# A change to a kernel

A Trainium2 kernel in raw Bass. Each change is traced through the code before it is run; then its result is given, and at the end why.

## The inputs

From the reference program:

~~~python
kernel_name = 'mk_metaformer_d1_conv_nhwc256_r4_1f0901'
~~~

The reference program's inputs, by name, type and shape:

~~~text
x: float32 [1, 128, 32, 64]
L0_conv_protein_pair: float32 [1, 128, 128, 64]
L0_conv_compound_pair: float32 [1, 32, 32, 64]
L0_conv_z_mask: float32 [1, 128, 32, 1]
L0_conv_ln_w: float32 [64]
L0_conv_ln_b: float32 [64]
L0_conv_lnc_w: float32 [32]
L0_conv_lnc_b: float32 [32]
L0_conv_g1_w: float32 [32, 64]
L0_conv_g1_b: float32 [32]
L0_conv_g2_w: float32 [32, 64]
L0_conv_g2_b: float32 [32]
L0_conv_l1_w: float32 [32, 64]
L0_conv_l1_b: float32 [32]
L0_conv_l2_w: float32 [32, 64]
L0_conv_l2_b: float32 [32]
L0_conv_eg_w: float32 [64, 64]
L0_conv_eg_b: float32 [64]
L0_conv_las_w: float32 [64, 32]
L0_conv_las_b: float32 [64]
L0_ffn_W_gat: float32 [64, 16]
L0_ffn_att_src: float32 [4, 4]
L0_ffn_att_dst: float32 [4, 4]
L0_ffn_b_gat: float32 [16]
L0_ffn_ln_gamma: float32 [16]
L0_ffn_ln_beta: float32 [16]
L0_ffn_W1: float32 [4, 64, 128]
L0_ffn_b1: float32 [4, 128]
L0_ffn_W2: float32 [4, 128, 64]
L0_ffn_b2: float32 [4, 64]
L0_ffn_edge_index: int32 [2, 262144]
~~~

## The kernel

This version passes the check below. Parts that the changes do not touch are left out, as marked.

~~~python
from contextlib import ExitStack
import concourse.bass as bass
from concourse import mybir
from concourse.alu_op_type import AluOpType as ALU
F32 = mybir.dt.float32
BF16 = mybir.dt.bfloat16
I32 = mybir.dt.int32
ACT = mybir.ActivationFunctionType
AX = mybir.AxisListType
P = 128
NC = 32
E = 64
C = 32
NODES = P * NC
LAST = NODES - 1
HEADS, EXPERTS = 4, 4
HF = HEADS * EXPERTS
ROW = HF + 2 * HEADS
HIDDEN = 2 * E
EDGES = 262144
EC = EDGES // P
OWNED = NC * NODES
NONE = -1.0e30
FOLDS = (1024, 512, 256, 128)
TAKES = (16, 24, 32, 48)
LIST = FOLDS[-1] + sum(TAKES)
SLOTS = 176
Y2 = P * 8
TAKE23, TAKE4 = 40, 8
W2 = 2 * P + TAKE23 + TAKE4
RPG = 2
FEATS = 8
RPT = P // FEATS
# ... lines 34 to 41 left out
PAIRS_F = EXPERTS * 4
PARTS = (0, 112, 152, SLOTS)
SOMETIMES = (160, 168)
# ... lines 45 to 54 stand in the diff
    def up(self):
        self.n += 1
        return 1
def build(nc, x, pp, comp, edges, early, late, out,
          force_general=False):
    ctx = ExitStack()
    def sb(name, shape, dt=F32):
        return ctx.enter_context(nc.sbuf_tensor(name, shape, dt))
    def sem(name):
        return ctx.enter_context(nc.semaphore(name))
    node_rows = nc.dram_tensor("node_rows", (NODES, ROW), F32, kind="Internal").ap()
# ... lines 66 to 69 left out
    stage_b = sb("stage_b", [P, EXPERTS * NC * E])
    stage_c = sb("stage_c", [P, 6400])
    def carve(region, dt=F32):
        at = [0]
        def take(*shape):
            n = 1
            for d in shape:
                n *= d
            words = n if dt == F32 or dt == I32 else n // 2
            ap = region[:, at[0]:at[0] + words]
            at[0] += words
            assert at[0] <= region.shape[1]
            if dt != F32:
                ap = ap.bitcast(dt)
            if len(shape) == 1:
                return ap
            names = "abcd"[:len(shape)]
            sizes = {c: d for c, d in zip(names, shape)}
            return ap.rearrange(f"p ({' '.join(names)}) -> p {' '.join(names)}", **sizes)
        return take
# ... lines 90 to 95 left out
    a4 = carve(stage_a, I32)
    gen_dst, gen_src = a4(EC), a4(EC)
    gen_keys, gen_plain = (stage_a[:, n * EC:(n + 1) * EC] for n in (2, 3))
    a5 = carve(stage_a[:, 4 * EC:16384])
# ... lines 100 to 104 left out
    payload = a5(HEADS + HF)
    escore, emax, expo = a5(HEADS), a5(HEADS), a5(2, HEADS)
# ... lines 107 to 117 stand in the diff
    abT = b1_(8, P)
    nb = b1_(NC, C)
    ab2 = nb.rearrange("p j c -> p (j c)").rearrange("p (c k) -> p c k", k=NC)
    yexp = carve(stage_b)(EXPERTS, NC, E)
    edst, esrc = stage_c[:, 0:EC].bitcast(I32), stage_c[:, EC:2 * EC].bitcast(I32)
    gath = carve(stage_c)(SLOTS, ROW)
    c1b_ = carve(stage_c, BF16)
    feats = c1b_(FEATS, LIST)
    turned_feats = c1b_(P // RPT, LIST)
    c1_ = carve(stage_c[:, FEATS * LIST:SLOTS * ROW])
    coll = c1_(Y2)
    keyi = carve(stage_c[:, FEATS * LIST:], I32)(5, LIST)
    clamped = carve(stage_c[:, SLOTS * ROW:6400])(EC)
# ... lines 131 to 137 left out
    ident = sb("ident", [P, P])
# ... lines 139 to 143 left out
    ones_col = sb("ones_col", [P, P])
    iota_j = sb("iota_j", [P, NC])
    iota_i = sb("iota_i", [P, NC], I32)
# ... lines 147 to 153 stand in the diff
    parts = sb("parts", [3, 2, 4 * E], BF16)
    ones_row = sb("ones_row", [3, P], BF16)
    before = sb("before", [P, EXPERTS, EXPERTS])
    bias1 = sb("bias1", [3, 4 * E])
    beta_mean = sb("beta_mean", [P, EXPERTS])
    early_w, late_w = sb("early_w", [P, EARLY_W]), sb("late_w", [P, LATE_W])
    ew, lw = carve(early_w[:, :]), carve(late_w[:, :])
    wT, lasT = ew(3 * E), ew(E)
    bdz, bdp, bdcp = ew(2, 3 * E), ew(2, E), ew(2, E)
# ... lines 163 to 169 stand in the diff
    xr = sb("xr", [P, 4, XT])
    tT = sb("tT", [P, 2, 4, P])
# ... lines 172 to 177 left out
    rows = sb("rows", [P, NC, ROW])
    last_row = sb("last_row", [P, ROW])
# ... lines 180 to 185 stand in the diff
    hp2, hq2, hr, fs = (left[:, 512 * n:512 * (n + 1)] for n in range(4))
    hx, fy = work[:, 0:512], work[:, 512:1024]
    hq3, hx1, fx2 = (work[:, 1024 + 256 * n:1280 + 256 * n] for n in range(3))
    hm, hn = left[:, 0:256], left[:, 256:512]
    hb, hz, fw, fc = (left[:, 512 + 128 * n:640 + 128 * n] for n in range(4))
    CLAMPED_TAKES = ((fc, 40), (fw, 16), (fx2, 24), (fy, 32), (fs, 8))
    cidx = work[:, W3:2 * W3].bitcast(I32)
    cdigit = work[:, 0:W3].bitcast(I32)
    hi16, lo16 = work[:, 2 * W3:5 * W3 // 2].bitcast(BF16), work[:, W3:3 * W3 // 2].bitcast(BF16)
# ... lines 195 to 201 left out
    counts = sb("counts", [P, 5])
# ... lines 203 to 216 left out
    odd_i = sb("odd_i", [P, 1], I32)
    count_i = sb("count_i", [P, 64], I32)
# ... lines 219 to 225 stand in the diff
    count_k = bdc[:, :, :, :].rearrange("p a b c -> p (a b c)").bitcast(BF16).rearrange("p (k c) -> p k c", c=REP)
    tgt_ps = bank[7][:, 0:SLOTS]
    digit_ps = [bank[6 + h][:, 0:W3 // 2] for h in range(2)]
    pair_ps = bank[4][:, 0:P]
    per_key_ps = bank[4][:, P:P + 64]
    vec, act_, pe_, pool_ = sem("vec"), sem("act"), sem("pe"), sem("pool")
    x_in, edges_in, comp_in, params_in = (sem(n) for n in ("x_in", "edges_in", "comp_in", "params_in"))
    pp_in = [sem(f"pp_in{n}") for n in range(P // GT)]
    consts = sem("consts")
    bias_made, bias_copied, weights_scaled = sem("bias_made"), sem("bias_copied"), sem("weights_scaled")
    diagonals_zero = sem("diagonals_zero")
    summed, centered, squared, sumsq, normed = sem("summed"), sem("centered"), sem("squared"), sem("sumsq"), sem("normed")
# ... lines 238 to 244 stand in the diff
    x1_ready, xn_centered, xn_squared, xn_sumsq, xn_std, xn_ready, gat_done, rows_ready, rows_stored, last_in = (
        sem(n) for n in ("x1_ready", "xn_centered", "xn_squared", "xn_sumsq", "xn_std", "xn_ready", "gat_done",
                         "rows_ready", "rows_stored", "last_in"))
    keys_ready, keys_counted, feats_ready, feats_stored, feats_in, shown, keys_taken = (
        sem(n) for n in ("keys_ready", "keys_counted", "feats_ready", "feats_stored", "feats_in", "shown",
# ... lines 250 to 252 left out
        sem(n) for n in ("more_ready", "more_summed", "more_known", "gathered_more", "last_gathered"))
    clamped_parts = sem("clamped_parts")
    numbers, row_weights = sem("numbers"), sem("row_weights")
    missing_ready, missing_summed, flag_ready, idx_ready, tails_ready, head_started = (
        sem(n) for n in ("missing_ready", "missing_summed", "flag_ready", "idx_ready", "tails_ready", "head_started"))
    gathered = [sem(f"gathered{n}") for n in range(len(PARTS) - 1)]
    onehots_ready, hist_used, hist_copied, hist_summed, counting_ready = (
        sem(n) for n in ("onehots_ready", "hist_used", "hist_copied", "hist_summed", "counting_ready"))
# ... lines 261 to 267 stand in the diff
    def v3(ap, inner):
        return ap.rearrange("p (a b) -> p a b", b=inner)
    def wide(ap, n):
        return ap.unsqueeze(2).to_broadcast([ap.shape[0], ap.shape[1], n])
    NX, NCP, NPR, NLAS = NC // 2, 1, P // 8, NC // 8
# ... lines 273 to 285 left out
    EARLY = NX + NCP + 8
# ... lines 287 to 295 left out
    def _(sp):
# ... lines 297 to 318 left out
        with sp.If(sp.value_load(flag[0:1, 0:1], min_val=0, max_val=1) > 0):
# ... lines 320 to 324 left out
            sp.wait_ge(gen_written, 16 * EC)
# ... lines 326 to 328 left out
        for n, (a, b) in enumerate(zip(OUT_PARTS, OUT_PARTS[1:])):
# ... lines 330 to 334 left out
        sp.wait_ge(out_stored, 16 * (len(OUT_PARTS) - 1))
    @block.gpsimd
# ... lines 337 to 343 stand in the diff
        g.dma_start(late_w[:, :], late).then_inc(late_in, 16)
        g.memset(ident[:, :], 0.0).then_inc(pool_, t.up())
        g.memset(ones_col[:, :], 1.0).then_inc(pool_, t.up())
        g.memset(ones_row[:, :], 1.0).then_inc(pool_, t.up())
        g.memset(eps[:, 0:1], 1e-6).then_inc(pool_, t.up())
        g.memset(eps[:, 1:2], 1e-5).then_inc(pool_, t.up())
        g.iota(iota_i[:, :], [[1, NC]], base=0, channel_multiplier=0).then_inc(pool_, t.up())
        g.iota(own_i[:, :], [[0, 1]], base=0, channel_multiplier=SLOTS).then_inc(pool_, t.up())
        g.memset(row_block[:, :], 1.0).then_inc(pool_, t.up())
        g.memset(before[:, :, :], 0.0).then_inc(pool_, t.up())
        pool.wait_ge(pool_, t.n)
        g.affine_select(out=ident[:, :], in_=ident[:, :], compare_op=ALU.not_equal, fill=1.0, base=0,
                        pattern=[[-1, P]], channel_multiplier=1).then_inc(pool_, t.up())
        g.tensor_copy(iota_j[:, :], iota_i[:, :]).then_inc(pool_, t.up())
        g.tensor_copy(own[:, :], own_i[:, :]).then_inc(pool_, t.up())
        for e in range(1, EXPERTS):
            g.memset(before[:, e, 0:e], 1.0).then_inc(pool_, t.up())
        pool.wait_ge(pool_, t.n)
        for sign, base in ((1, 0), (-1, FEATS - 1)):
            g.affine_select(out=row_block[:, :], in_=row_block[:, :], compare_op=ALU.is_ge, fill=0.0, base=base,
                            pattern=[[-sign * FEATS, RPT]], channel_multiplier=sign).then_inc(pool_, t.up())
            pool.wait_ge(pool_, t.n)
        pool.wait_ge(row_weights, 1)
        g.tensor_tensor(owner_w[:, :, :], row_w[:, :].unsqueeze(1).to_broadcast([P, RPT, P]), wide(row_block[:, :], P),
                        ALU.mult).then_inc(pool_, t.up())
        pool.wait_ge(pool_, t.n)
        g.tensor_tensor(same_pair[:, :].rearrange("p (u v) -> p u v", v=2),
                        ident[:, 0:P:2].unsqueeze(2).to_broadcast([P, 64, 2]),
                        ident[:, 1:P:2].unsqueeze(2).to_broadcast([P, 64, 2]), ALU.add).then_inc(pool_, t.up())
        g.iota(count_i[:, :], [[1, 64]], base=FIRST_K, channel_multiplier=0).then_inc(pool_, t.up())
# ... lines 374 to 384 stand in the diff
            part = tiles[:, a:a + m, :]
            g.tensor_scalar(tmean[:, a:a + m], tsum[:, a:a + m], 1.0 / E, None, ALU.mult).then_inc(pool_, t.up())
            pool.wait_ge(pool_, t.n)
            g.tensor_tensor(part, xin[:, a:a + m, :] if a < XT else part, wide(tmean[:, a:a + m], E), ALU.subtract) \
# ... lines 389 to 405 stand in the diff
                        ALU.mult).then_inc(masked_ab, 1)
        g.tensor_tensor(ab[:, :, 0:C], ab[:, :, 0:C], wide(mask[:, :], C), ALU.mult).then_inc(masked_ab, 1)
        g.tensor_tensor(sig[:, :, E:2 * E], sig[:, :, E:2 * E], wide(mask[:, :], E), ALU.mult).then_inc(masked_ab, 1)
        pool.wait_ge(blocks_done, 2)
        g.tensor_copy(count_k, count_i[:, :].unsqueeze(2).to_broadcast([P, 64, REP])).then_inc(counting_ready, 1)
        g.memset(gath[:, SOMETIMES[0]:SLOTS, :], 0.0).then_inc(pool_, t.up())
        pool.wait_ge(pool_, t.n)
        pool.wait_ge(rows_stored, 16)
        for n, (a, b) in enumerate(zip(PARTS, PARTS[1:])):
# ... lines 415 to 468 left out
    def _(act):
        a_ = nc.scalar
        t = Tally(act_)
        def square(n):
# ... lines 473 to 476 left out
            a_.activation(v3(squares[n % 2][:, 0:m * E], E), tiles[:, a:a + m, :], ACT.Square).then_inc(squared, 1)
        def copy_turned(n, dst):
            act.wait_ge(turned, n + 1)
            a_.activation(dst, v3(bank[n % 2][:, :], P), ACT.Copy).then_inc(copied, 1)
        def copy_tile(n):
            if n >= 2:
                act.wait_ge(projected, 4 * (n - 1) if n - 2 < 4 else (NX + NCP if n - 2 == 4 else NX + NCP + n - 6))
            copy_turned(n, tT[:, n % 2])
        def sigmoid(n):
            act.wait_ge(projected, n + 1)
            ps = project_bank(n)
            if n < NX:
                a_.activation(sig[:, x_tiles(n), :], v3(ps[:, 0:6 * E], 3 * E)[:, :, E:3 * E], ACT.Sigmoid) \
                    .then_inc(sigmoided, 1)
            else:
# ... lines 492 to 518 stand in the diff
            else:
                if n in (5, 7):
# ... lines 521 to 529 stand in the diff
            act.wait_ge(bank_read, NX + 1)
            act.wait_ge(diagonals_zero, 1)
            for r in range(4):
                for c4 in range(4):
                    ins = a_.activation(bdc[C * c4:C * (c4 + 1), :, c4, r:NC:4],
                                        cpw[C * r:C * (r + 1), :, c4:C:4].rearrange("k t g -> k g t"), ACT.Copy)
            ins.then_inc(bdc_ready, 1)
        def pair_bank(n):
            sigmoid(n)
            k = n - NX - NCP
# ... lines 540 to 546 left out
        for m in range(SHOWS):
# ... lines 548 to 562 left out
            elif m == AT_TURN_NB + 1:
                act.wait_ge(projected, NX + NCP + NPR)
# ... lines 565 to 567 left out
        a_.activation(nstat[:, 2], nstat[:, 1], ACT.Sqrt, bias=eps[:, 1:2], scale=1.0 / E).then_inc(xn_std, 1)
# ... lines 569 to 572 left out
        def gelu(k):
            act.wait_ge(hidden_done, k + 1)
            if k >= 2:
                act.wait_ge(y_done, k - 1)
# ... lines 577 to 591 stand in the diff
            for what in (carry, wgt):
                a_.activation(what[:, :, a:b], what[:, :, a:b], ACT.Exp).then_inc(exps_done, 1)
# ... lines 594 to 604 stand in the diff
        act.wait_ge(flag_ready, 1)
        with act.If(act.value_load(flag[0:1, 0:1], min_val=0, max_val=1) > 0):
            with act.Fori(0, EC) as step:
                act.wait_ge(gen_exp, step + 1)
                a_.activation(expo, expo, ACT.Exp).then_inc(gen_exped, 1)
        act.wait_ge(fin_wanted, 1)
        a_.activation(fin[:, 0:3], fin[:, 0:3], ACT.Exp).then_inc(fin_done, 1)
        act.wait_ge(fin_wanted, 2)
        a_.activation(nstat[:, 2], nstat[:, 1], ACT.Sqrt, bias=eps[:, 1:2], scale=1.0 / HF).then_inc(fin_done, 1)
        act.wait_ge(fin_wanted, 3)
        a_.activation(fin[:, 3], fin[:, 3], ACT.Exp).then_inc(fin_done, 1)
    @block.tensor
    def _(pe):
        p_ = nc.tensor
# ... lines 619 to 623 left out
        def turn(n, sources):
            if n >= 2:
                pe.wait_ge(copied, n - 1)
            for m, src in enumerate(sources):
                mm = p_.transpose(bank[n % 2][:, P * m:P * (m + 1)], src, ident[:, :])
# ... lines 629 to 632 left out
        def project_x(n, b, m):
            for q in range(2):
                if n + q >= 4:
                    pe.wait_ge(bank_read, n + q - 3)
                p_.matmul(v3(project_bank(n + q)[:, 0:6 * E], 3 * E), ones_row[:, :],
                          zbias[:, 0:3 * E].unsqueeze(1).to_broadcast([3, 2, 3 * E]), start=True, stop=False,
                          skip_group_check=True)
            for h in range(2):
                for q in range(2):
                    half = slice(E * q, E * (q + 1))
                    mm = p_.matmul(project_bank(n + q)[:, 3 * E * h:3 * E * (h + 1)], tT[half, b, m + h, :],
# ... lines 644 to 646 left out
        def project_comp(n, b):
            pe.wait_ge(bank_read, n - 3)
            ps = project_bank(n)
            p_.matmul(v3(ps[:, :], E), ones_row[:, :], cbias[:, :].unsqueeze(1).to_broadcast([3, 8, E]),
                      start=True, stop=False, skip_group_check=True)
            for m in range(4):
                mm = p_.matmul(ps[:, 2 * E * m:2 * E * (m + 1)], tT[:, b, m, :], bdcp.rearrange("p a b -> p (a b)"),
                               start=False, stop=True, skip_group_check=True)
            mm.then_inc(projected, 1)
        def project_protein(n, b):
            pe.wait_ge(bank_read, n - 1)
            ps = bank[2 + n % 2]
            p_.matmul(v3(ps[:, :], E), ones_row[:, :], pbias[:, :].unsqueeze(1).to_broadcast([3, 8, E]),
                      start=True, stop=False, skip_group_check=True)
            for m in range(4):
                mm = p_.matmul(ps[:, 2 * E * m:2 * E * (m + 1)], tT[:, b, m, :], bdp.rearrange("p a b -> p (a b)"),
# ... lines 663 to 688 left out
        def blocks(g):
            ps = bank[6 + g // 4][:, P * (g % 4):P * (g % 4 + 1)]
            p_.matmul(ps, abT[:, g, :], bdc[:, g].rearrange("p c j -> p (c j)"), start=True, stop=False,
                      skip_group_check=True)
            for c in range(4):
                mm = p_.matmul(ps[:, NC * c:NC * (c + 1)], ppc[:, 4 * g + c, :], ab[:, :, 4 * g + c], start=False,
# ... lines 695 to 697 left out
        def project_last(m):
# ... lines 699 to 702 left out
            ps = bank[2 + k % 2]
            p_.matmul(v3(ps[:, :], E), ones_row[:, :], zbias[:, 3 * E:4 * E].unsqueeze(1).to_broadcast([3, 8, E]),
                      start=True, stop=False, skip_group_check=True)
            for h in range(2):
                g = 2 * m + h
                mm = p_.matmul(ps[:, 4 * E * h:4 * E * (h + 1)], tT[:, g // 4, g % 4, :],
                               bdlas.rearrange("p a b -> p (a b)"), start=False, stop=True, skip_group_check=True)
            mm.then_inc(projected, 1)
        for m in range(SHOWS):
# ... lines 712 to 717 left out
            for r in range(RPG):
                row = RPG * m + r
                ps, keys = bank[4 + m % 2][:, LIST * r:LIST * (r + 1)], turned_feats[:, row // RPT, :]
                mm = p_.matmul(ps, owner_w[:, row % RPT, :], keys, start=True, stop=True, skip_group_check=True)
# ... lines 722 to 751 left out
        for u in range(NC // 2):
            mm = p_.matmul(bank[6][:, 2 * HF * u:2 * HF * (u + 1)], xnT[:, u, :], wgat2[:, :, :].rearrange("p q f -> p (q f)"),
                           start=True, stop=True, skip_group_check=True)
        mm.then_inc(gat_done, 1)
        def hidden(k):
# ... lines 757 to 759 left out
            for q in range(2):
                mm = p_.matmul(bank[q][:, :], w1s[E * q:E * (q + 1), e, :],
# ... lines 762 to 781 stand in the diff
            for c in range(PAIRS):
                mm = p_.matmul(pair_ps, high[:, :, c], low[:, :, c], start=(b == 0 and c == 0),
                               stop=(b == OHB - 1 and c == PAIRS - 1))
            mm.then_inc(hist_used, 1)
        pe.wait_ge(bank_read, NX + NCP + NPR + NLAS)
        hidden(0)
        for k in range(PAIRS_F):
# ... lines 789 to 796 stand in the diff
                p_.matmul(bank[5][:, 0:len(SOMETIMES)], ones_col[:, :], more[:, :], start=True, stop=True) \
# ... lines 798 to 804 stand in the diff
        pe.wait_ge(more_known, 1)
        p_.matmul(bank[5][:, 0:1], ones_col[:, :], counts[:, 2:3], start=True, stop=False)
        p_.matmul(bank[5][:, 0:1], ones_col[:, :], counts[:, 4:5], start=False, stop=True).then_inc(missing_summed, 1)
        pe.wait_ge(flag_ready, 1)
        with pe.If(pe.value_load(flag[0:1, 0:1], min_val=0, max_val=1) > 0):
            pe.wait_ge(y_copied, PAIRS_F)
            with pe.Fori(0, EC) as step:
                pe.wait_ge(gen_idx, step + 1)
                p_.matmul(bank[0][:, 0:P], dst1.to_broadcast([P, P]), ident[:, :], start=True, stop=True).then_inc(gen_same, 1)
                pe.wait_ge(gen_score, step + 1)
                for h in range(HEADS):
                    mm = p_.matmul(bank[1][:, P * h:P * (h + 1)], escore[:, h:h + 1].to_broadcast([P, P]), ident[:, :],
                                   start=True, stop=True)
                mm.then_inc(gen_others, 1)
# ... lines 819 to 821 left out
    def _(dve):
# ... lines 823 to 838 left out
        def settle():
            dve.wait_ge(vec, t.n)
# ... lines 841 to 870 left out
        v.tensor_scalar(plain_src, esrc, float(LAST), None, ALU.is_lt).then_inc(vec, t.up())
        v.scalar_tensor_tensor(ktmp, edst, float(NODES), esrc, ALU.mult, ALU.add).then_inc(vec, t.up())
        dve.wait_ge(vec, t.n - 1)
        v.scalar_tensor_tensor(plain, edst, float(NODES), plain_src, ALU.is_lt, ALU.mult).then_inc(vec, t.up())
        settle()
# ... lines 876 to 887 stand in the diff
            taken = FOLDS[-1]
            for n, (take, width) in enumerate(zip(TAKES, FOLDS)):
                if r < take // 8:
                    top = cand1[:, taken + 8 * r:taken + 8 * r + 8]
                    if not replace:
                        v.max(top, smaller_of[n]).then_inc(vec, t.up())
                    elif r < take // 8 - 1:
                        v.match_replace(smaller_of[n], top, smaller_of[n], 0.0).then_inc(vec, t.up())
# ... lines 896 to 902 stand in the diff
        v.reciprocal(xr[:, 1], xr[:, 0]).then_inc(vec, t.up())
        settle()
        v.scalar_tensor_tensor(xr[:, 2], tssq[:, 0:XT], 1.0 / E, xr[:, 1], ALU.mult, ALU.mult).then_inc(vec, t.up())
# ... lines 906 to 908 left out
        dve.wait_ge(std2_x, 1)
# ... lines 910 to 918 stand in the diff
        for k in range(3):
# ... lines 920 to 924 left out
            if k == 0:
                v.tensor_scalar(zbias[:, :], part, ident[0:3, 0:1], None, ALU.mult).then_inc(vec, t.up())
            else:
                v.scalar_tensor_tensor(zbias[:, :], part, ident[0:3, k:k + 1], zbias[:, :], ALU.mult, ALU.add) \
                    .then_inc(vec, t.up())
            settle()
        v.tensor_copy(v3(cbias[:, :], C), v3(zbias[:, 0:2 * E], E)[:, :, 0:C]).then_inc(bias_copied, 1)
        v.tensor_copy(v3(pbias[:, :], C), v3(zbias[:, 0:2 * E], E)[:, :, C:E]).then_inc(bias_copied, 1)
        def make_features():
            outer, middle, inner, top_i = (keyi[:, n] for n in range(1, 5))
            spare = rows[:, :, :].rearrange("p j r -> p (j r)")
            outer_at, middle_at, inner_at = (spare[:, LIST * n:LIST * (n + 1)] for n in range(3))
            spare_i = dslot[:, :, :].rearrange("p h l -> p (h l)")
            mid_i, bottom_i = (spare_i[:, LIST * n:LIST * (n + 1)].bitcast(I32) for n in range(2))
            far = cand2[:, 0:LIST]
            v.memset(feats[:, 4, :], PENALTY).then_inc(vec, t.up())
            settle()
            v.tensor_scalar(keyi[:, 0], cand1[:, :], -1.0, None, ALU.add).then_inc(vec, t.up())
            settle()
            v.tensor_single_scalar(outer, keyi[:, 0], 22, ALU.arith_shift_right).then_inc(vec, t.up())
            for part, by, mask_ in ((middle, 20, 3), (inner, 17, 7)):
                v.tensor_scalar(part, keyi[:, 0], by, mask_, ALU.arith_shift_right, ALU.bitwise_and).then_inc(vec, t.up())
            for part, bits in ((top_i, 0x10000), (mid_i, 0xFF00), (bottom_i, 0xFF)):
                v.tensor_single_scalar(part, keyi[:, 0], bits, ALU.bitwise_and).then_inc(vec, t.up())
            settle()
            for part, digit, centre in ((outer_at, outer, -2.0), (middle_at, middle, -2.0), (inner_at, inner, -4.0)):
                v.tensor_scalar(part, digit, centre, None, ALU.add).then_inc(vec, t.up())
            v.tensor_copy(feats[:, 5], top_i).then_inc(vec, t.up())
            v.tensor_copy(feats[:, 6], mid_i).then_inc(vec, t.up())
            v.tensor_scalar(feats[:, 7], bottom_i, 1.0, None, ALU.add).then_inc(vec, t.up())
            dve.wait_ge(vec, t.n - 3)
            for n, part in enumerate((outer_at, middle_at, inner_at)):
                v.tensor_scalar(feats[:, 1 + n], part, PENALTY, None, ALU.mult).then_inc(vec, t.up())
            v.scalar_tensor_tensor(far, outer_at, PENALTY, outer_at, ALU.mult, ALU.mult).then_inc(vec, t.up())
            for part in (middle_at, inner_at):
                dve.wait_ge(vec, t.n - (1 if part is middle_at else 2))
                v.scalar_tensor_tensor(part, part, PENALTY, part, ALU.mult, ALU.mult).then_inc(vec, t.up())
            settle()
            v.tensor_tensor(far, far, middle_at, ALU.add).then_inc(vec, t.up())
            settle()
            v.tensor_tensor(feats[:, 0], far, inner_at, ALU.add).then_inc(vec, t.up())
            settle()
            v.engine_nop().then_inc(feats_ready, 1)
        def read_bank(n):
            dve.wait_ge(sigmoided, n + 1)
            ps = project_bank(n)
            if n < NX:
                v.tensor_tensor(ab[:, x_tiles(n), :], v3(ps[:, 0:6 * E], 3 * E)[:, :, 0:E], sig[:, x_tiles(n), 0:E],
                                ALU.mult).then_inc(bank_read, 1)
            elif n < NX + NCP:
                v.tensor_tensor(cpw[:, :, :], v3(ps[:, :], E)[:, :, 0:C], psig[:, n % 2], ALU.mult).then_inc(bank_read, 1)
            else:
# ... lines 977 to 1010 stand in the diff
                v.max(dest[:, 8 * r:8 * r + 8], source[:, :]).then_inc(vec, t.up())
# ... lines 1012 to 1016 left out
        def clamped_rest():
            def halves(ap):
                return ap[:, 0:ap.shape[1] // 2], ap[:, ap.shape[1] // 2:]
            def split(larger, smaller, a, b):
                v.tensor_tensor(larger, a, b, ALU.max).then_inc(vec, t.up())
                v.tensor_tensor(smaller, a, b, ALU.min).then_inc(vec, t.up())
            dve.wait_ge(normed, len(groups))
# ... lines 1024 to 1166 left out
        v.tensor_scalar(local[:, :], locali[:, 0], 0.0, None, ALU.is_ge).then_inc(vec, t.up())
# ... lines 1168 to 1170 left out
        v.tensor_reduce(counts[:, 1:2], local[:, :], AX.X, ALU.add).then_inc(vec, t.up())
        settle()
# ... lines 1173 to 1182 stand in the diff
        v.tensor_reduce(per_dst[:, :], seg, AX.X, ALU.add).then_inc(vec, t.up())
        settle()
        v.tensor_scalar(present[:, :], per_dst[:, :], 0.5, None, ALU.is_gt).then_inc(vec, t.up())
        v.tensor_tensor_scan(upto[:, :], ones_col[:, 0:NC], per_dst[:, :], 0.0, ALU.mult, ALU.add).then_inc(vec, t.up())
# ... lines 1187 to 1189 left out
        v.tensor_scalar(tailf[:, :], upto[:, :], counts[:, 1:2], -1.0, ALU.add, ALU.add).then_inc(vec, t.up())
# ... lines 1191 to 1201 left out
        for j in range(NC):
            for h in range(HEADS):
# ... lines 1204 to 1206 left out
                else:
                    dve.wait_ge(dslot_done, HEADS * (j - 1) + h + 1)
# ... lines 1209 to 1215 stand in the diff
            settle()
            v.tensor_scalar(digit, cdigit, float(FIRST_K), None, ALU.add).then_inc(vec, t.up())
# ... lines 1218 to 1494 left out
def laid_out(inputs):
# ... lines 1496 to 1499 left out
    ffn = {n: np.asarray(inputs[f"L0_ffn_{n}"]) for n in ("W_gat", "att_src", "att_dst", "b_gat", "ln_gamma", "ln_beta",
# ... lines 1501 to 1508 left out
    last = conv["las_w"].T
    bias = np.zeros((P, 4 * E), np.float32)
    bias[0:3] = np.concatenate([conv[n] for n in ("l1_b", "l2_b", "g1_b", "g2_b", "eg_b", "las_b")])
    early = np.concatenate([
        np.tile(one, (2, 1)), np.tile(last, (4, 1)), diagonal(one, 2),
        diagonal(np.concatenate([conv["l2_w"].T, conv["g2_w"].T], axis=1), 2),
        diagonal(np.concatenate([conv["l1_w"].T, conv["g1_w"].T], axis=1), 2), diagonal(last, 4),
        np.stack([np.tile(conv["ln_w"], 2), np.tile(conv["ln_b"], 2), np.tile(conv["lnc_w"], 4),
                  np.tile(conv["lnc_b"], 4)], axis=1),
        conv["z_mask"].reshape(P, NC), bias], axis=1)
# ... lines 1519 to 1525 stand in the diff
NAMES = ["x", "protein_pair", "compound_pair", "edge_index", "early", "late"]
# ... lines 1527 to 1538 left out
~~~

## The check

Each version is built for the chip and then run in the instruction-level simulator with its race detector on. The run must end, and the outputs must be finite and agree with the reference within bounds. A version can fail by a data race, a semaphore race, a deadlock, NaN or inf, wrong values, a read of memory that it has not written, or a refusal by the build. The simulator fills memory that was never written with NaN and refuses most reads of bytes that still belong to an earlier tile. The race detector takes semaphore waits and drains, with what follows from them, as order. Queue order serves between TensorE's matmuls and transposes, except in the row-tile case below; on another engine it does not order a compute instruction's write after an earlier compute instruction's read, whatever the distance. It also counts as data races, when nothing orders them, two engines on one PSUM bank and 32-partition quadrant, reads included; two matmuls from different row tiles of one tiling mode into one bank and quadrant; and two Pool instructions in which different Q7 cores both read or both write the same 16 partitions, the cores being counted from each operand's start partition. A wait on an engine's compute instruction covers its earlier compute instructions. Most reads of SBUF or PSUM bytes last written under another tensor's name are refused, padding included.

## Change 1, to the kernel above

~~~diff
--- before.py
+++ after.py
@@ -45,10 +45,11 @@
 OUT_PARTS = (0, 11, 21, NC)
 COUNT_FROM = PAIRS_F - OHB
 KNOW_MORE_AT = COUNT_FROM
-EARLY_W, LATE_W = 3 * E + E + 10 * E + 4 * E + 4 + NC + 4 * E, 7 * HF + EXPERTS * (HIDDEN + E + 2)
+EARLY_W, LATE_W = 3 * E + E + 10 * E + 4 * E + 4 + NC + 4 * E, 7 * HF + EXPERTS * (HIDDEN + 2 * E + 1)
 XT, CT = NC, NC * NC // P
 TILES = XT + CT + P
 GT = 16
+BATCH = 7
 class Tally:
     def __init__(self, sem):
         self.sem, self.n = sem, 0
@@ -107,11 +108,9 @@
     key1, valid1, dst1, rank1, write1 = (a5(1) for _ in range(5))
     gi = carve(stage_a[:, 16384 - 8:16384], I32)(8)
     yscratch = stage_a[:, TILES * E:TILES * E + EC]
-    ktmp, plain_src, plain, dst_next = (stage_b[:, n * EC:(n + 1) * EC] for n in range(4))
-    dst_ok = ktmp
+    ktmp, plain_src, plain, dst_left = (stage_b[:, n * EC:(n + 1) * EC] for n in range(4))
     f1_ = carve(stage_b[:, EC:3 * EC])
     larger_of = [f1_(n) if n > FOLDS[-1] else None for n in FOLDS]
-    smaller_of = [f1_(n) for n in FOLDS]
     b1_ = carve(stage_b)
     sig = b1_(NC, 2 * E)
     ab = b1_(NC, E)
@@ -147,7 +146,7 @@
     own_i = sb("own_i", [P, 1], I32)
     own = sb("own", [P, 1])
     eps = sb("eps", [P, 2])
-    limits = sb("limits", [P, 3])
+    limits = sb("limits", [P, 1])
     zbias = sb("zbias", [3, 4 * E], BF16)
     pbias = sb("pbias", [3, E], BF16)
     cbias = sb("cbias", [3, E], BF16)
@@ -163,7 +162,7 @@
     scaled = early_w[:, 4 * E:4 * E + 10 * E]
     bdlas, affine, mask, bias_in = ew(4, E), ew(4), ew(NC), ew(4 * E)[0:3, :]
     wgat2, att, gat_aff = lw(2, HF), lw(2, HF), lw(3, HF)
-    w1s, w2s, b1s, b2s = lw(EXPERTS, HIDDEN), lw(EXPERTS, E), lw(EXPERTS), lw(EXPERTS)
+    w1s, w2s, b1s, b2r = lw(EXPERTS, HIDDEN), lw(EXPERTS, E), lw(EXPERTS), lw(EXPERTS, E)
     xin = sb("xin", [P, NC, E])
     stats = sb("stats", [P, 5 * TILES])
     tsum, tmean, tssq, tstd, trstd = (stats[:, n * TILES:(n + 1) * TILES] for n in range(5))
@@ -180,6 +179,8 @@
     number_i, outer_i, middle_i, inner_i = (xnT[:, n, :].bitcast(I32) for n in range(4))
     outer_f, middle_f, inner_f, square_f, square_2, square_3, pf = (xnT[:, n, :] for n in range(4, 11))
     work = xn[:, :, :].rearrange("p j e -> p (j e)")
+    f2_ = carve(work)
+    smaller_of = [f2_(n) for n in FOLDS]
     ccand = stats[:, 0:W3]
     left = clamped
     hp1, hq1 = work[:, 0:1024], work[:, 1024:2048]
@@ -219,7 +220,6 @@
     nclamp = sb("nclamp", [P, NC])
     hid = sb("hid", [P, 2, 4, P])
     hids = [hid, owner_w[:, :, :].rearrange("p a b -> p (a b)").bitcast(F32).rearrange("p (b t n) -> p b t n", b=2, t=4)]
-    yt = tT[:, :, :, :].rearrange("p b t n -> p b (t n)")
     squares = [squares_a, hid[:, :, :, :].rearrange("p b t n -> p (b t n)")]
     hatt = squares_a.rearrange("p (s j f) -> p s j f", s=2, j=NC)
     bank = [ctx.enter_context(nc.psum_tensor(f"bank{n}", [P, 512], F32)) for n in range(8)]
@@ -238,7 +238,7 @@
     std_x, std_rest, rstd, var2_x, std2_x = sem("std_x"), sem("std_rest"), sem("rstd"), sem("var2_x"), sem("std2_x")
     turned, copied, projected, sigmoided, bank_read = sem("turned"), sem("copied"), sem("projected"), \
         sem("sigmoided"), sem("bank_read")
-    limits_set, keys_folded, clamped_ready = (sem(n) for n in ("limits_set", "keys_folded", "clamped_ready"))
+    limits_set, keys_folded = (sem(n) for n in ("limits_set", "keys_folded"))
     masked_ab, bdc_ready, blocks_done, nb_centered, nb_squared, nb_sumsq, nb_std, nb_ready = (
         sem(n) for n in ("masked_ab", "bdc_ready", "blocks_done", "nb_centered", "nb_squared", "nb_sumsq", "nb_std",
                          "nb_ready"))
@@ -261,7 +261,6 @@
     exps_wanted, exps_done, slots_ready, slots_stored, tails_in = (
         sem(n) for n in ("exps_wanted", "exps_done", "slots_ready", "slots_stored", "tails_in"))
     hidden_done, gelued, y_done, y_copied = sem("hidden_done"), sem("gelued"), sem("y_done"), sem("y_copied")
-    yt_copied, y_turned = sem("yt_copied"), sem("y_turned")
     gate_ready, out_last_ready = sem("gate_ready"), sem("out_last_ready")
     fin_wanted, fin_done, out_ready, out_stored = sem("fin_wanted"), sem("fin_done"), sem("out_ready"), sem("out_stored")
     groups = [(0, GT), (GT, GT), (XT, CT)] + [(XT + CT + GT * n, GT) for n in range(P // GT)]
@@ -337,7 +336,7 @@
     def _(pool):
         g = nc.gpsimd
         t = Tally(pool_)
-        for n, value in enumerate((1.0, 0.5 - LAST, NODES - 0.5)):
+        for n, value in enumerate((float(NODES),)):
             g.memset(limits[:, n:n + 1], value).then_inc(limits_set, 1)
         g.iota(number_i, [[1, P]], base=0, channel_multiplier=0).then_inc(numbers, 1)
         g.iota(feat_i[:, 0:1], [[0, 1]], base=0, channel_multiplier=1).then_inc(numbers, 1)
@@ -374,11 +373,6 @@
         pool.wait_ge(pool_, t.n)
         g.memset(per_dst[:, :], 0.0).then_inc(consts, 1)
         g.memset(bdc[:, :, :, :], 0.0).then_inc(diagonals_zero, 1)
-        def clamped_keys():
-            pool.wait_ge(clamped_parts, 1)
-            g.tensor_tensor(clamped, clamped, dst_ok, ALU.mult).then_inc(pool_, t.up())
-            pool.wait_ge(pool_, t.n)
-            g.tensor_tensor(clamped, clamped, dst_next, ALU.mult).then_inc(clamped_ready, 1)
         def center(n):
             a, m = groups[n]
             pool.wait_ge(summed, n + 1)
@@ -389,17 +383,16 @@
                 .then_inc(centered, 1)
         def divide(n):
             a, m = groups[n]
-            pool.wait_ge(rstd, 1 if a < XT else 2)
+            pool.wait_ge(rstd, 1 if a < XT else (2 if n < BATCH else 3))
             pool.wait_ge(squared, n + 1)
             part = tiles[:, a:a + m, :]
             g.tensor_tensor(part, part, wide(trstd[:, a:a + m], E), ALU.mult).then_inc(normed, 1)
-        for which in (range(2), range(2, len(groups))):
-            for n in which:
+        for centers, divides in ((range(2), range(2)), (range(2, BATCH + 2), range(2, BATCH)),
+                                 (range(BATCH + 2, len(groups)), range(BATCH, len(groups)))):
+            for n in centers:
                 center(n)
-            for n in which:
+            for n in divides:
                 divide(n)
-            if which[0] == 0:
-                clamped_keys()
         pool.wait_ge(bank_read, NX)
         pool.wait_ge(params_in, 16)
         g.tensor_tensor(ab2, ab[:, :, C:E].rearrange("p k c -> p c k"), mask[:, :].unsqueeze(1).to_broadcast([P, C, NC]),
@@ -492,27 +485,27 @@
                 if n >= NX + 2:
                     act.wait_ge(bank_read, n - 1)
                 a_.activation(psig[:, n % 2], v3(ps[:, :], E)[:, :, C:E], ACT.Sigmoid).then_inc(sigmoided, 1)
-        act.wait_ge(limits_set, 3)
+        act.wait_ge(limits_set, 1)
         act.wait_ge(edges_in, 32)
-        a_.activation(dst_next, edst, ACT.Identity, bias=limits[:, 0:1])
-        a_.activation(clamped, esrc, ACT.Sign, bias=limits[:, 1:2]).then_inc(act_, t.up())
-        act.wait_ge(keys_ready, 1)
-        a_.activation(dst_ok, edst, ACT.Sign, bias=limits[:, 2:3], scale=-1.0).then_inc(act_, t.up())
-        act.wait_ge(act_, t.n)
-        a_.activation(clamped, clamped, ACT.Relu)
-        a_.activation(dst_ok, dst_ok, ACT.Relu).then_inc(clamped_parts, 1)
+        a_.activation(dst_left, edst, ACT.Relu, bias=limits[:, 0:1], scale=-1.0).then_inc(clamped_parts, 1)
+        act.wait_ge(clamped_parts, 1)
+        a_.activation(yscratch, dst_left, ACT.Sign, accum_out=counts[:, 0:1]).then_inc(keys_counted, 1)
         square(0)
         square(1)
         act.wait_ge(sumsq, 2)
         a_.activation(xr[:, 0], tssq[:, 0:XT], ACT.Sqrt, bias=eps[:, 0:1], scale=1.0 / E).then_inc(std_x, 1)
         act.wait_ge(var2_x, 1)
         a_.activation(xr[:, 3], xr[:, 2], ACT.Sqrt, bias=eps[:, 1:2]).then_inc(std2_x, 1)
-        a_.activation(yscratch, work, ACT.Sign, accum_out=counts[:, 0:1]).then_inc(keys_counted, 1)
-        act.wait_ge(clamped_ready, 1)
-        act.wait_ge(keys_counted, 1)
-        a_.activation(yscratch, clamped, ACT.Sign, accum_out=counts[:, 3:4]).then_inc(keys_counted, 1)
+        split = XT + CT + GT * (BATCH - 3)
+        batches = ((XT, split, BATCH), (split, TILES, len(groups)))
+        def root_of_rest(n):
+            a, b, after = batches[n]
+            act.wait_ge(sumsq, after)
+            a_.activation(tstd[:, a:b], tssq[:, a:b], ACT.Sqrt, bias=eps[:, 1:2], scale=1.0 / E).then_inc(std_rest, 1)
         for n in range(2, len(groups)):
             square(n)
+            if n == BATCH + 1:
+                root_of_rest(0)
             if n == 2:
                 copy_tile(0)
                 copy_tile(1)
@@ -521,9 +514,7 @@
                     copy_tile((n - 1) // 2)
                 for m in range(2):
                     sigmoid(2 * (n - 3) + m)
-        act.wait_ge(sumsq, len(groups))
-        a_.activation(tstd[:, XT:TILES], tssq[:, XT:TILES], ACT.Sqrt, bias=eps[:, 1:2], scale=1.0 / E) \
-            .then_inc(std_rest, 1)
+        root_of_rest(1)
         copy_tile(4)
         copy_tile(5)
         def compound_diagonals():
@@ -577,15 +568,10 @@
             for q in range(2):
                 a_.activation(hids[k % 2][:, q].rearrange("p t n -> p (t n)"), bank[q][:, :], ACT.Gelu,
                               bias=b1s[:, k // 4:k // 4 + 1]).then_inc(gelued, 1)
-        def copy_yt(k):
-            act.wait_ge(y_done, k + 1)
-            if k >= 2:
-                act.wait_ge(y_turned, k - 1)
-            a_.activation(yt[:, k % 2], bank[2][:, :], ACT.Identity, bias=b2s[:, k // 4:k // 4 + 1]).then_inc(yt_copied, 1)
         def copy_y(k):
             e, b = k // 4, k % 4
-            act.wait_ge(y_turned, k + 1)
-            a_.activation(yexp[:, e, 8 * b:8 * b + 8, :], v3(bank[3][:, :], E), ACT.Copy).then_inc(y_copied, 1)
+            act.wait_ge(y_done, k + 1)
+            a_.activation(yexp[:, e, 8 * b:8 * b + 8, :], v3(bank[2 + k % 2][:, :], E), ACT.Copy).then_inc(y_copied, 1)
         def exponentials(n):
             a, b = PARTS[n], PARTS[n + 1]
             act.wait_ge(exps_wanted, n + 1)
@@ -594,11 +580,7 @@
         for k in range(PAIRS_F):
             gelu(k)
             if k >= 1:
-                copy_yt(k - 1)
-            if k >= 2:
-                copy_y(k - 2)
-        copy_yt(PAIRS_F - 1)
-        copy_y(PAIRS_F - 2)
+                copy_y(k - 1)
         copy_y(PAIRS_F - 1)
         for n in range(len(PARTS) - 1):
             exponentials(n)
@@ -762,20 +744,17 @@
                                xnT[E * q:E * (q + 1), 4 * b:4 * b + 4, :].rearrange("p t n -> p (t n)"), start=True, stop=True)
             mm.then_inc(hidden_done, 1)
         def expert_out(k):
-            if k >= 1:
-                pe.wait_ge(yt_copied, k)
+            if k >= 2:
+                pe.wait_ge(y_copied, k - 1)
+            ps = bank[2 + k % 2]
+            p_.matmul(v3(ps[:, :], E), ones_col[0:1, :], b2r[0:1, k // 4, :].unsqueeze(1).to_broadcast([1, 8, E]),
+                      start=True, stop=False, skip_group_check=True)
             pe.wait_ge(gelued, 2 * k + 2)
-            for q in range(2):
-                mm = p_.matmul(bank[2][E * q:E * (q + 1), :], w2s[:, k // 4, :],
-                               hids[k % 2][:, q].rearrange("p t n -> p (t n)"), start=True, stop=True, skip_group_check=True)
+            for m in range(4):
+                for q in range(2):
+                    mm = p_.matmul(ps[:, E * (2 * m + q):E * (2 * m + q + 1)], hids[k % 2][:, q, m, :], w2s[:, k // 4, :],
+                                   start=False, stop=True, skip_group_check=True)
             mm.then_inc(y_done, 1)
-        def turn_back(k):
-            if k >= 1:
-                pe.wait_ge(y_copied, k)
-            pe.wait_ge(yt_copied, k + 1)
-            for m in range(4):
-                mm = p_.transpose(bank[3][:, P * m:P * (m + 1)], yt[:, k % 2, P * m:P * (m + 1)], ident[:, :])
-            mm.then_inc(y_turned, 1)
         def histogram(b):
             pe.wait_ge(onehots_ready, b + 1)
             high, low = (onehot[:, b % 2, h].rearrange("p k (a c) -> p (k a) c", a=2) for h in range(2))
@@ -789,8 +768,6 @@
             if k < PAIRS_F - 1:
                 hidden(k + 1)
             expert_out(k)
-            if k >= 1:
-                turn_back(k - 1)
             if k == KNOW_MORE_AT:
                 pe.wait_ge(more_ready, 1)
                 pe.wait_ge(keys_taken, SHOWS)
@@ -798,7 +775,6 @@
                     .then_inc(more_summed, 1)
             if k >= COUNT_FROM:
                 histogram(k - COUNT_FROM)
-        turn_back(PAIRS_F - 1)
         pe.wait_ge(hist_copied, 1)
         p_.matmul(per_key_ps, same_pair[:, :], histo[:, :], start=True, stop=True).then_inc(hist_summed, 1)
         pe.wait_ge(missing_ready, 1)
@@ -876,12 +852,15 @@
         v.scalar_tensor_tensor(work, ktmp, 1.0, plain, ALU.add, ALU.mult).then_inc(keys_ready, 1)
         total(0)
         total(1)
+        dve.wait_ge(clamped_parts, 1)
+        v.scalar_tensor_tensor(left, esrc, float(LAST), dst_left, ALU.is_ge, ALU.mult).then_inc(vec, t.up())
         dve.wait_ge(keys_ready, 1)
         for n, width in enumerate(FOLDS):
             source = work if n == 0 else larger_of[n - 1]
             larger = larger_of[n] if width > FOLDS[-1] else cand1[:, 0:width]
             a, b = source[:, 0:width], source[:, width:2 * width]
             v.tensor_tensor(larger, a, b, ALU.max).then_inc(vec, t.up())
+            settle()
             v.tensor_tensor(smaller_of[n], a, b, ALU.min).then_inc(*((keys_folded, 1) if n == 0 else (vec, t.up())))
             settle()
         def sweep_keys(r, replace):
@@ -896,7 +875,9 @@
                 taken += take
             settle()
         dve.wait_ge(keys_folded, 1)
-        sweep_keys(0, False)
+        dve.wait_ge(params_in, 16)
+        v.tensor_scalar(scaled, scaled, affine[:, 0:1], None, ALU.mult).then_inc(weights_scaled, 1)
+        v.tensor_scalar(bdlas, bdlas, affine[:, 2:3], None, ALU.mult).then_inc(weights_scaled, 1)
         total_sq(0)
         total_sq(1)
         dve.wait_ge(std_x, 1)
@@ -910,9 +891,6 @@
         v.reciprocal(xr[:, 3], xr[:, 3]).then_inc(vec, t.up())
         settle()
         v.tensor_tensor(trstd[:, 0:XT], xr[:, 1], xr[:, 3], ALU.mult).then_inc(rstd, 1)
-        dve.wait_ge(params_in, 16)
-        v.tensor_scalar(scaled, scaled, affine[:, 0:1], None, ALU.mult).then_inc(weights_scaled, 1)
-        v.tensor_scalar(bdlas, bdlas, affine[:, 2:3], None, ALU.mult).then_inc(weights_scaled, 1)
         dve.wait_ge(bias_made, 1)
         v.tensor_tensor(bias1[:, :], bank[7][0:3, 0:4 * E], bias_in[:, :], ALU.add).then_inc(vec, t.up())
         settle()
@@ -977,34 +955,44 @@
                 m = n - NX - NCP
                 v.tensor_tensor(ppc[:, :, 8 * m:8 * m + 8].rearrange("p c i -> p i c"), v3(ps[:, :], E)[:, :, 0:C],
                                 psig[:, n % 2], ALU.mult).then_inc(bank_read, 1)
-        sweep_keys(0, True)
+        split = XT + CT + GT * (BATCH - 3)
+        batches = ((XT, split), (split, TILES))
+        def reciprocal_of_rest(n):
+            a, b = batches[n]
+            dve.wait_ge(std_rest, n + 1)
+            v.reciprocal(trstd[:, a:b], tstd[:, a:b]).then_inc(rstd, 1)
         total(3)
-        sweep_keys(1, False)
-        sweep_keys(1, True)
         total(4)
         total_sq(2)
-        sweep_keys(2, False)
-        sweep_keys(2, True)
         for n in range(5, len(groups)):
             total(n)
             total_sq(n - 2)
+            if n == BATCH + 2:
+                reciprocal_of_rest(0)
             read_bank(2 * n - 10)
             read_bank(2 * n - 9)
-            if n == 5:
-                sweep_keys(3, False)
-                sweep_keys(3, True)
-                sweep_keys(4, False)
-                sweep_keys(4, True)
-                sweep_keys(5, False)
-            elif n == 6:
-                make_features()
         total_sq(len(groups) - 2)
         total_sq(len(groups) - 1)
+        reciprocal_of_rest(1)
         for n in range(NX - 4, NX):
             read_bank(n)
-        dve.wait_ge(std_rest, 1)
-        v.reciprocal(trstd[:, XT:TILES], tstd[:, XT:TILES]).then_inc(rstd, 1)
-        for n in range(NX, EARLY):
+        sweep_keys(0, False)
+        sweep_keys(0, True)
+        sweep_keys(1, False)
+        read_bank(NX)
+        sweep_keys(1, True)
+        sweep_keys(2, False)
+        read_bank(NX + 1)
+        sweep_keys(2, True)
+        sweep_keys(3, False)
+        sweep_keys(3, True)
+        read_bank(NX + 2)
+        sweep_keys(4, False)
+        sweep_keys(4, True)
+        sweep_keys(5, False)
+        read_bank(NX + 3)
+        make_features()
+        for n in range(NX + 4, EARLY):
             read_bank(n)
         def merge(source, dest, between):
             for r in range(SLOTS // 8):
@@ -1173,10 +1161,8 @@
         for n, slots in enumerate(SOMETIMES):
             v.tensor_scalar(more[:, n:n + 1], counts[:, 1:2], float(slots), None, ALU.is_gt) \
                 .then_inc(*((more_ready, 1) if slots == SOMETIMES[-1] else (vec, t.up())))
+        dve.wait_ge(keys_counted, 1)
         v.tensor_tensor(counts[:, 2:3], counts[:, 0:1], counts[:, 1:2], ALU.subtract).then_inc(vec, t.up())
-        dve.wait_ge(keys_counted, 2)
-        settle()
-        v.tensor_tensor(counts[:, 2:3], counts[:, 2:3], counts[:, 3:4], ALU.add).then_inc(vec, t.up())
         every_j = tgt_ps.unsqueeze(1).to_broadcast([P, NC, SLOTS])
         v.tensor_tensor(seg, every_j, wide(iota_j[:, :], SLOTS), ALU.is_equal).then_inc(seg_ready, 1)
         dve.wait_ge(seg_ready, 1)
@@ -1209,7 +1195,7 @@
                     v.scalar_tensor_tensor(dslot[:, h], seg[:, j, :], a_dst, dslot[:, h], ALU.mult, ALU.add) \
                         .then_inc(dslot_done, 1)
         clamped_rest()
-        v.tensor_scalar(cidx, ccand, -1.0, None, ALU.add).then_inc(vec, t.up())
+        v.tensor_scalar(cidx, ccand, -1.0, float(NODES), ALU.mult, ALU.add).then_inc(vec, t.up())
         settle()
         for digit, (op, by) in ((hi16, (ALU.arith_shift_right, 6)), (lo16, (ALU.bitwise_and, 63))):
             v.tensor_single_scalar(cdigit, cidx, by, op).then_inc(vec, t.up())
@@ -1519,7 +1505,8 @@
     every = [np.broadcast_to(ffn[n].reshape(1, HF), (P, HF)) for n in ("att_src", "att_dst", "b_gat", "ln_gamma", "ln_beta")]
     late = np.concatenate([
         diagonal(ffn["W_gat"], 2), *every, np.tile(ffn["W1"].transpose(1, 0, 2).reshape(E, EXPERTS * HIDDEN), (2, 1)),
-        ffn["W2"].transpose(1, 0, 2).reshape(HIDDEN, EXPERTS * E), ffn["b1"].T, np.tile(ffn["b2"].T, (2, 1))], axis=1)
+        ffn["W2"].transpose(1, 0, 2).reshape(HIDDEN, EXPERTS * E), ffn["b1"].T,
+        np.broadcast_to(ffn["b2"].reshape(1, EXPERTS * E), (P, EXPERTS * E))], axis=1)
     arrays = {"x": inputs["x"], "protein_pair": inputs["L0_conv_protein_pair"], "compound_pair": inputs["L0_conv_compound_pair"],
               "edge_index": inputs["L0_ffn_edge_index"], "early": early, "late": late}
     return {f"in_{n}": np.ascontiguousarray(a) for n, a in arrays.items()}
~~~

### Trace

1. Hunks in order.
- LATE_W goes from 7·HF+4·194 to 7·HF+4·257; `BATCH = 7` is new.
- `dst_next`, `dst_ok` give way to `dst_left` (stage_b words 6144..8192). `smaller_of` leaves stage_b for `work`. `limits` becomes [P,1].
- `b2s` becomes `b2r` (EXPERTS,E). `yt`, `clamped_ready`, `yt_copied`, `y_turned` go.
- Pool: one limits memset, `clamped_keys` gone, center/divide in three rounds, rstd waits 1/2/3.
- ACT: `dst_left` by Relu, count by Sign, `root_of_rest` in two parts, `copy_yt` gone, `copy_y` from bank 2+k%2.
- PE: `expert_out` gives the node-major result directly; `turn_back` gone.
- DVE: writes `left`, one added settle, weights scaled earlier, sweeps and `make_features` later, two reciprocals, keys_counted 1, `cidx` = NODES − value. Host: late layout.

2. Late layout. The carve takes w1s 512, w2s 256, b1s 4, b2r 256 after 7·HF = 112: 1140 words. The host concatenates W1, W2, b1.T, then b2 broadcast, in that order. The old `b2.T` tiled twice gave 128 rows, so b2 is (4,64), and reshape(1,256) suits the carve. Growth is 252 words, about 1 KB per partition; the total cannot be formed.

3. Encoding. Relu(4096 − dst) is 1..4096 for dst < 4096 and 0 above; exact in fp32. `left` = (esrc ≥ 4095)·dst_left. Decoding −v + 4096 returns dst. An empty entry, formerly −1, becomes 4096: high digit 64, low 0. `count_i` has 64 values from FIRST_K, so digit 64 is one past the last and should match none; FIRST_K itself is left out.
The count: before, plain edges plus clamped edges, each requiring dst < NODES. Now sign(dst_left) counts all edges with dst < NODES. Equal sums, and one `keys_counted` increment meets one wait of 1.

4. Does dropping ACT's `act.wait_ge(keys_ready, 1)` expose ktmp? Sigmoid writes sig, words 0..4096, over ktmp, plain_src and larger_of (2048..3840). Before the first sigmoid, ACT passes `act.wait_ge(sumsq, 2)`. DVE issues total_sq(0), total_sq(1) after all four folds, and a wait on an instruction covers the earlier ones. All reads of those words have ended.

5. Folds in place. n=0: max reads work[0:1024] and work[1024:2048]; settle; min writes work[0:1024] exactly over its own first input. The min increments keys_folded, not vec, so the following settle does not cover it. n=1's min writes work[1024:1536], which n=0's min read. Is that unordered? Between them n=1's max increments vec and the new settle waits for it; that covers the earlier min. n=2 writes 1536..1792, n=3 1792..1920, within 2048. Closed by the added settle.
Xn's proper contents and the hp1/hq1 uses come after the early read_banks, behind the sweeps on the same DVE stream with settles.

6. `dst_left`: ACT writes, increments clamped_parts; ACT itself waits before Sign, DVE waits before its `left`. DVE is the only new writer of `clamped` (words 4224..6272). keyi (1984..3224) and feats (0..992) overwrite edst and esrc in make_features: the ACT read of edst is behind clamped_parts, the DVE read of esrc behind many settles. abT and nb reuse dst_left's words much later, behind sigmoided, which follows Sign on ACT. `yscratch` is written earlier than before; the stage_a lines near it are left out, yet it starts past tiles (10752), where no printed early writer stands.

7. Batches. Groups: 0 and 1 are x, 2 is comp, 3..10 protein. split = 40+64 = 104, so groups 2..6 are tiles 32..104 and 7..10 are 104..168. ACT after square(8) waits sumsq 7, which is groups 0..6: right. tssq columns written meanwhile by DVE start at 104, disjoint.

8. Is there a cycle? Pool centers 2..8, divides 2..6 at rstd 2, then centers 9, 10.
- square(8) needs centered 9, so total(8), issued by DVE at n=8; rstd 2 is not needed. sumsq 7 comes from total_sq(6), also n=8.
- DVE n=9: total(9), total_sq(7) (squared 8, ACT n=7), then std_rest 1 from ACT n=8. ACT n=7's sigmoid(9) needs project 9, bank_read 6, from DVE n=7. Holds.
- rstd reaches 2, Pool divides, center(9) needs summed 10: done. ACT n=9 proceeds; sigmoid(13) needs bank_read 10, from DVE n=9.
- DVE n=10: total(10), total_sq(8), read_banks 10 and 11 at sigmoided 12 (ACT n=8). ACT n=10: sigmoid(15) needs bank_read 12. total_sq(10) needs squared 11, and square(10) precedes those sigmoids. root_of_rest(1) at sumsq 11, reciprocal gives rstd 3, divides 7..10.
No cycle, and normed still rises in group order.

9. Sweeps and make_features now stand among read_bank(16..19). They depend on cand1 and smaller_of only, both settled; feats_ready has no printed earlier waiter that feeds those read_banks.

10. `expert_out`. k=0 writes bank 2, k=1 bank 3; PE earlier waited for bank_read of all banks, so readers of both are gone. k=2 waits y_copied 1 (bank 2 read); k=15 waits 14. ACT: gelu(1), copy_y(0) at y_done 1; gelu(2) at y_done 1; copy_y(15) last. No mutual wait.
The bias matmul has K=1, output [128,8,64], start=True over the whole bank; the Trainium skill's PSUM page says this clears the bank's bits and sets those of the columns written, so the eight following matmuls with start=False add. Column block 2m+q equals the old turned order. Row tiles: K=1 against K=128 are different tiling modes, and the K=3 bias in project_comp has the same form before K=128 matmuls, so the rule about one mode does not apply. Operands are fp32 SBUF. ones_col is set by Pool long before; b2r arrives with w1s and w2s in one DMA.

11. copy_y overwrites stage_b one step earlier than before. Its wait on y_done follows hidden, xnT and all bank_reads, so readers of sig, ab and nb are behind it.

12. Limits: one memset, wait 1, bias [P,1]. counts[:,2] is written once, after keys_counted and a settled counts[:,1].

13. Weighing: the riskiest access is the in-place `smaller_of` in `work`, closed by the new settle in each fold; next is the split Sqrt, closed by sumsq 7. What remains is in left-out lines: FIRST_K, the space total, stage_a's tail. The forecast is that the version passes.

Verdict before the run: it passes the check (chance of passing: 83 in 100).

### Result

The version passed the check. It also gave the right result on a Trainium2 chip.

## Why change 1 passed

A near version failed with a data race:

~~~text
RaceCondition: Single-core race (core 0)
READ(stage_b) without proper synchronization with prior op WRITE(stage_b) which is DVE instruction #95, but this READ is only synchronized with DVE instructions through #93.
Prior Instruction I-2705 : DVE TensorTensor wait:S[sigmoided]>=13 out=[dt.float32@stage_b_set+5632:[[8192, 128], [128, 2], [1, 64]]] in=[dt.float32@bank2_set:[[512, 128], [192, 2], [1, 64]], dt.float32@stage_b_set+3072:[[8192, 128], [256, 2], [1, 64]]] op=AluOpType.mult  update:S[bank_read]++1
Current Instruction I-2715 : DVE Max out=[dt.float32@cand1_set+200:[[248, 128], [1, 8]]] in=[dt.float32@stage_b_set+5632:[[8192, 128], [1, 128]]]  update:S[vec]++1
~~~

From that version to this one:

~~~diff
--- before.py
+++ after.py
@@ -112,5 +112,4 @@
     f1_ = carve(stage_b[:, EC:3 * EC])
     larger_of = [f1_(n) if n > FOLDS[-1] else None for n in FOLDS]
-    smaller_of = [f1_(n) for n in FOLDS]
     b1_ = carve(stage_b)
     sig = b1_(NC, 2 * E)
@@ -181,4 +180,6 @@
     outer_f, middle_f, inner_f, square_f, square_2, square_3, pf = (xnT[:, n, :] for n in range(4, 11))
     work = xn[:, :, :].rearrange("p j e -> p (j e)")
+    f2_ = carve(work)
+    smaller_of = [f2_(n) for n in FOLDS]
     ccand = stats[:, 0:W3]
     left = clamped
@@ -860,4 +861,5 @@
             a, b = source[:, 0:width], source[:, width:2 * width]
             v.tensor_tensor(larger, a, b, ALU.max).then_inc(vec, t.up())
+            settle()
             v.tensor_tensor(smaller_of[n], a, b, ALU.min).then_inc(*((keys_folded, 1) if n == 0 else (vec, t.up())))
             settle()
~~~

The riskiest move is the deferral of `sweep_keys` behind the x-tile calls of `read_bank`. `ab` fills words 4096..6144 of stage_b. In the near version `smaller_of` came from the same carve as `larger_of`, at 3840..5760, under `ab` and the tail of `sig`.

The message names the pair. The DVE write at 5632 with `sigmoided` >= 13 is `read_bank(12)`, tiles 24 and 26 (a step of 128 words is two tiles). The Max at 5632, 128 wide, into cand1 at 200 is `sweep_keys(0, False)` on `smaller_of[3]`. The write raises only `bank_read`, and between it and this Max no settle waits for a later DVE instruction, so nothing covers it. From the code, a wait alone would not have helped, since the products had already replaced the keys (not run).

This version takes `f2_ = carve(work)`, so the arrays lie in 0..1920 of `work`, which `read_bank` does not write. That puts the minimum over the first fold's inputs. The added `settle()` orders it after the maximum's reads; in the next fold it also orders the minimum's write after the first minimum's reads, which the check requires even on one engine. The ACT Sign that read `work` is also gone.

The earlier kernel kept the old layout safely: rounds 0 to 2 preceded `read_bank(0)`. Rounds 3 to 5 read only 5376..5760, while the two calls before them wrote 4096..4352.

The trace in hindsight. The forecast was right. Step 5 decided most of it: it places the four arrays in `work` and closes the in-place minimum with the new settle. The ground is partly missed. Step 9 says the sweeps "depend on cand1 and smaller_of only, both settled" without asking whether the `read_bank` calls now ahead of them write over `smaller_of`, the fault of the near version. Steps 3, 4, 6, 8 and 11 lean on left-out lines (`FIRST_K`, the total helpers, parts of the stage_a layout, the PE order), and step 10 guesses at tiling modes. The pass settles for these inputs the order, space and value doubts.

To carry over. When reads of a scratch array are moved behind other work, list the words which that work writes and compare them with the array's place in each carve. If the array is then moved onto its own inputs, look for a wait between their last read and the overwrite.
